# A change to a kernel

A Trainium2 kernel in raw Bass. Each change is traced through the code before it is run; then its result is given, and at the end why.

## The inputs

From the reference program:

~~~python
kernel_name = 'mk_xattn_ffn_d1_seqx_r4_57a114'
~~~

The reference program's inputs, by name, type and shape:

~~~text
x: float32 [2, 1024, 256]
ctx_1024: float32 [2, 77, 256]
mask_BxS2_if1: int32 [2, 77]
L0_xattn_W: float32 [256, 256]
L0_xattn_diagonal: float32 [256]
L0_ffn_in_proj_w: float32 [768, 256]
L0_ffn_in_proj_b: float32 [768]
L0_ffn_out_proj_w: float32 [256, 256]
L0_ffn_out_proj_b: float32 [256]
L0_ffn_ln1_g: float32 [256]
L0_ffn_ln1_b: float32 [256]
L0_ffn_ln2_g: float32 [256]
L0_ffn_ln2_b: float32 [256]
L0_ffn_wg: float32 [256, 8]
L0_ffn_w1: float32 [8, 256, 1024]
L0_ffn_b1: float32 [8, 1024]
L0_ffn_w2: float32 [8, 1024, 256]
L0_ffn_b2: float32 [8, 256]
~~~

## The kernel

This version passes the check below. Parts that the changes do not touch are left out, as marked.

~~~python
from contextlib import ExitStack
import concourse.bass as bass
from concourse import mybir
ALU = mybir.AluOpType
ACT = mybir.ActivationFunctionType
AX = mybir.AxisListType
F32 = mybir.dt.float32
BF16 = mybir.dt.bfloat16
I32 = mybir.dt.int32
P = 128
EPS = 1e-5
# ... lines 12 to 18 stand in the diff
    NJ = N // P
    T = L * NJ
    DC = D // P
    FT = FF // P
    H = 4
# ... lines 24 to 29 stand in the diff
            return ctx.enter_context(nc.sbuf_tensor(name, shape, dt))
        def sem(name):
            return ctx.enter_context(nc.semaphore(name))
# ... lines 33 to 41 stand in the diff
        shifted = sb("shifted", [P, L, S2])
        probs = sb("probs", [P, L, S2])
        probsT = sb("probsT", [S2, L * P])
        xres = sb("xres", [P, PW])
        h_sb = sb("h_sb", [P, 2, PW])
        hb = sb("hb", [P, 2, PW])
# ... lines 48 to 52 left out
        prod = sb("prod", [P, PW])
        o_sb = sb("o_sb", [P, PW])
        oT = sb("oT", [P, DC, L * P])
        r_sb = sb("r_sb", [P, PW])
        rg = sb("rg", [P, PW])
        y1 = sb("y1", [P, 2, PW])
# ... lines 59 to 64 stand in the diff
        nmax = sb("nmax", [P, L])
        esum = sb("esum", [P, L])
        rsum = sb("rsum", [P, L])
        dsc = sb("dsc", [P, L * H])
# ... lines 69 to 71 left out
        prec = sb("prec", [P, L * H])
        pr = sb("pr", [P, L * H])
        logits = sb("logits", [P, L, NJ, E])
        gmax = sb("gmax", [P, T])
# ... lines 76 to 87 stand in the diff
        slot = sb("slot", [P, T], I32)
        raw = sb("raw", [P, 5 * DC, D])
        w_raw, win_raw, wo_raw = raw[:, 0:DC, :], raw[:, DC:4 * DC, :], raw[:, 4 * DC:5 * DC, :]
        wT = sb("wT", [P, DC, D])
# ... lines 92 to 96 left out
        mask_i = sb("mask_i", [P, L * S2], I32)
        nmask = sb("nmask", [P, L, S2])
        diag_sb = sb("diag_sb", [DC, P])
        ndcol = sb("ndcol", [P, DC])
# ... lines 101 to 108 stand in the diff
        b12p = sb("b12p", [P, E * D])
        b12 = raw[:, 0:E, :].rearrange("p e d -> p (e d)")
        rows = {n: sb(f"row_{n}", [P, D]) for n in ("bq", "bv", "bo", "g1", "be1", "g2", "be2")}
        b2row = sb("b2row", [P, E * D])
        ident = sb("ident", [P, P])
        ones = sb("ones", [P, P])
        onesb = sb("onesb", [P, P], BF16)
        before = sb("before", [P, P], BF16)
# ... lines 117 to 128 stand in the diff
        s_wx, s_ctx, s_win, s_wo = sem("wx_loaded"), sem("ctx_loaded"), sem("win_loaded"), sem("wo_loaded")
# ... lines 130 to 136 stand in the diff
        s_xn, s_xnTp, s_xnT = sem("xn_ready"), sem("xnT_psum"), sem("xnT_copied")
        s_x1p, s_x1 = sem("x1rep_psum"), sem("x1rep_ready")
        s_scp, s_shift, s_probs = sem("scores_psum"), sem("shifted_ready"), sem("probs_ready")
        s_prTp, s_prT, s_attp, s_xres = sem("probsT_psum"), sem("probsT_copied"), sem("attended_psum"), sem("xres_ready")
        s_h, s_hTp, s_hT, s_hd = sem("h_ready"), sem("hT_psum"), sem("hT_copied"), sem("hdiffT_ready")
        s_qp, s_kp, s_kvd, s_qv = sem("q_v_psum"), sem("k_v_diff_psum"), sem("k_v_diff_copied"), sem("q_v_biased")
        s_pd, s_pe2, s_o = sem("score_diff_ready"), sem("pair_exp_ready"), sem("o_ready")
        s_oTp, s_oT, s_prp = sem("oT_psum"), sem("oT_copied"), sem("projected_psum")
        s_r, s_y1 = sem("r_ready"), sem("y1_ready")
        s_y1Tp, s_y1T, s_lgp, s_lg = sem("y1T_psum"), sem("y1T_copied"), sem("logits_psum"), sem("logits_copied")
        s_wTp, s_wT = sem("w1T_psum"), sem("w1T_copied")
        s_w12p, s_w12, s_bp, s_b12 = sem("w12_psum"), sem("w12_copied"), sem("b12_step"), sem("b12_accumulated")
        s_hb, s_xb, s_y1c = sem("hb_ready"), sem("xb_ready"), sem("y1_kept")
        s_ln = {n: sem(f"ln_{n}_step") for n in "xhyz"}
        s_var = {n: sem(f"var_{n}_ready") for n in "xhyz"}
        s_ve = {n: sem(f"vareps_{n}_ready") for n in "xhyz"}
# ... lines 153 to 170 stand in the diff
        def both(t):
            return t.rearrange("p (l d) -> p l d", l=L)
        @block.sync
        def _(sp):
            for l in range(L):
                sp.dma_start(x_v[:, l, 0:1, :], x_t[:, l, 0:1, :]).then_inc(s_xl0, 16)
            sp.dma_start(w_raw[:, :, :], w_x.rearrange("(c p) d -> p c d", p=P)).then_inc(s_wx, 16)
            sp.dma_start(ctx_sb[:, :, :], ctx_in.rearrange("l s d -> s l d")).then_inc(s_ctx, 16)
            sp.dma_start(w1_sb[:, 0, :, :], w1[0].rearrange("(c p) f -> p c f", p=P)).then_inc(s_w1[0], 16)
            sp.dma_start(w2_sb[:, 0, :, :], w2[0].rearrange("(t p) d -> p t d", p=P)).then_inc(s_w2[0], 16)
            for l in range(L):
                sp.dma_start(x_v[:, l, 1:2, :], x_t[:, l, 1:2, :]).then_inc(s_xl1, 16)
            sp.dma_start(win_raw[:, :, :], w_in.rearrange("(c p) d -> p c d", p=P)).then_inc(s_win, 16)
# ... lines 184 to 191 stand in the diff
                    sp.wait_ge(s_w12p, e - 1)
                    sp.dma_start(w1_sb[:, par, :, :], w1[bass.ds(e, 1)].rearrange("e (c p) f -> p (e c) f", p=P)).then_inc(s_w1[par], 16)
                    sp.wait_ge(s_b12, e - 1)
# ... lines 195 to 231 stand in the diff
                if proj:
                    rstd("y", j - 2)
# ... lines 234 to 246 stand in the diff
                    step(i * 2 + par, par, True, True, True)
# ... lines 248 to 288 stand in the diff
            copy(wT[:, :, :].rearrange("p c h -> p (c h)"), TB[:, :], s_setT)
            act.wait_ge(s_ctxT, 1)
            copy(ctxT[:, :, :].rearrange("p c s -> p (c s)"), WA[:, 0:DC * L * S2], s_setT)
            act.wait_ge(s_b1T, 1)
            copy(b1T[:, :, :].rearrange("p t e -> p (t e)"), AC[:, 0:FT * E], s_setT)
            act.activation(ndcol[:, :], AC[:, FT * E:FT * E + DC], ACT.Copy, scale=-1.0).then_inc(s_dn, 1)
# ... lines 295 to 303 left out
            def step(j, par, cross, attn, proj):
                if cross:
                    w1T_copy(j, 0)
                    w1T_copy(j, 1)
                if attn:
                    act.wait_ge(s_hTp, j)
                    copy(hT[:, :, :].rearrange("p c n -> p (c n)"), TA[:, :], s_hT)
                if cross:
                    act.wait_ge(s_xnTp, j + 1)
                    copy(xnT[:, :, :].rearrange("p c n -> p (c n)"), TB[:, :], s_xnT)
                if proj:
                    act.wait_ge(s_oTp, j - 1)
                    copy(oT[:, :, :].rearrange("p c n -> p (c n)"), TA[:, :], s_oT)
                if cross:
                    act.wait_ge(s_x1p, j + 1)
                    act.activation(x1T[:, :, :].rearrange("p c n -> p (c n)"), TB[:, :], ACT.Relu).then_inc(s_x1, 1)
                if attn:
                    act.wait_ge(s_kp, j)
                    copy(kvd[:, :], BK[:, :], s_kvd)
                if cross:
                    w1T_copy(j, 2)
                    w1T_copy(j, 3)
                    act.wait_ge(s_shift, j + 1)
                    for l in range(L):
                        last = act.activation(probs[:, l, :], shifted[:, l, :], ACT.Exp, scale=-1.0,
                                              bias=nmax[:, l:l + 1], accum_out=esum[:, l:l + 1])
                    last.then_inc(s_probs, 1)
                    act.wait_ge(s_prTp, j + 1)
                    copy(probsT[:, :], TB[0:S2, 256:512], s_prT)
                if attn:
                    act.wait_ge(s_pd, j)
                    act.activation(pe2[:, :, :], dm[:, :, :], ACT.Exp, scale=HD ** -0.5).then_inc(s_pe2, 1)
# ... lines 336 to 342 stand in the diff
            step(0, 0, True, False, False)
            step(1, 1, True, True, False)
# ... lines 345 to 354 stand in the diff
        @block.vector
        def _(dve):
            def norm_stats(n, src, j, steps, at):
                for l in range(L):
                    dve.bn_stats(st[n][:, l, :], src[:, l, :]).then_inc(s_ln[n], 1)
                dve.wait_ge(s_ln[n], j * steps + (at + L))
                dve.tensor_copy(counts[:, :], st[n][:, :, 0])
                for l in range(L):
                    last = dve.bn_aggr(mv[n][:, l, :], st[n][:, l, :])
                last.then_inc(s_var[n], 1)
# ... lines 365 to 374 stand in the diff
                    last = normed("x", xn[:, l * D:(l + 1) * D], x_sb[:, bass.ds(j * PW + l * D, D)], l)
                last.then_inc(s_xn, 1)
            def scores_shift(j):
                dve.wait_ge(s_nm, 1)
                dve.wait_ge(s_scp, j + 1)
                for l in range(L):
                    last = dve.tensor_tensor_reduce(out=shifted[:, l, :], in0=TB[:, l * S2:(l + 1) * S2], in1=nmask[:, l, :],
                                                    scale=1.0, scalar=3.0e38, op0=ALU.add, op1=ALU.min, accum_out=nmax[:, l:l + 1])
                last.then_inc(s_shift, 1)
            def cross_out(j, par):
                dve.wait_ge(s_probs, j + 1)
                dve.reciprocal(rsum[:, :], esum[:, :]).then_inc(s_ln["h"], 1)
                dve.wait_ge(s_attp, j + 1)
                if not isinstance(j, int) or j > 0:
                    dve.wait_ge(s_xb, j)
                dve.wait_ge(s_ln["h"], j * 3 + 1)
                for l in range(L):
                    dve.scalar_tensor_tensor(xres[:, l * D:(l + 1) * D], TB[:, l * D:(l + 1) * D], rsum[:, l:l + 1],
                                             x_sb[:, bass.ds(j * PW + l * D, D)], ALU.mult, ALU.add).then_inc(s_xres, 1)
# ... lines 394 to 400 left out
            def diff(j):
                dve.wait_ge(s_hT, j)
                dve.tensor_tensor(hdT[:, :, :], hT[:, :, 0:P], hT[:, :, P:2 * P], ALU.subtract).then_inc(s_hd, 1)
            NATT = 10
            def attention_a(j):
                base = (j - 1) * NATT
                dve.wait_ge(s_qp, j)
                dve.tensor_tensor(qb[:, 0:D], BQ[:, 0:D], rows["bq"][:, :], ALU.add).then_inc(s_att, 1)
                dve.tensor_tensor(qb[:, D:2 * D], BV[:, D:2 * D], rows["bq"][:, :], ALU.add).then_inc(s_att, 1)
                dve.tensor_tensor(v1b[:, :], BV[:, 0:D], rows["bv"][:, :], ALU.add).then_inc(s_qv, 1)
                dve.wait_ge(s_kvd, j)
                dve.wait_ge(s_att, base + 2)
                dve.tensor_tensor(both(prod[:, :]), both(qb[:, :]), kvd[:, 0:D].unsqueeze(1).broadcast_to([P, L, D]), ALU.mult).then_inc(s_att, 1)
                dve.wait_ge(s_att, base + 3)
                dve.tensor_reduce(dsc[:, :], prod[:, :].rearrange("p (g d) -> p g d", d=HD), AX.X, ALU.add).then_inc(s_att, 1)
                dve.wait_ge(s_att, base + 4)
                dve.tensor_scalar(dm[:, 0, :], dsc[:, :], 0.0, None, ALU.min).then_inc(s_att, 1)
                dve.tensor_scalar(dm[:, 1, :], dsc[:, :], -1.0, 0.0, ALU.mult, ALU.min).then_inc(s_pd, 1)
            def attention_b(j):
                base = (j - 1) * NATT
                dve.wait_ge(s_pe2, j)
                dve.tensor_tensor(psum2[:, :], pe2[:, 0, :], pe2[:, 1, :], ALU.add).then_inc(s_att, 1)
                dve.wait_ge(s_att, base + 6)
                dve.reciprocal(prec[:, :], psum2[:, :]).then_inc(s_att, 1)
                dve.wait_ge(s_att, base + 7)
                dve.tensor_tensor(pr[:, :], pe2[:, 0, :], prec[:, :], ALU.mult).then_inc(s_att, 1)
                dve.wait_ge(s_att, base + 8)
                for l in range(L):
                    dve.tensor_tensor(prod[:, l * D:(l + 1) * D].rearrange("p (h d) -> p h d", d=HD),
                                             kvd[:, D:2 * D].rearrange("p (h d) -> p h d", d=HD),
                                             pr[:, l * H:(l + 1) * H].unsqueeze(2).broadcast_to([P, H, HD]), ALU.mult).then_inc(s_att, 1)
                dve.wait_ge(s_att, base + 10)
                if not isinstance(j, int) or j > 1:
                    dve.wait_ge(s_oTp, j - 1)
                for l in range(L):
                    dve.tensor_tensor(o_sb[:, l * D:(l + 1) * D], prod[:, l * D:(l + 1) * D], v1b[:, :], ALU.add).then_inc(s_o, 1)
            def project(j, par):
                dve.wait_ge(s_prp, j - 1)
                dve.wait_ge(s_hb, j - 1)
                dve.tensor_tensor(r_sb[:, :], TA[:, :], hb[:, par, :], ALU.add).then_inc(s_r, 1)
                dve.wait_ge(s_r, j - 1)
                norm_stats("y", both(r_sb[:, :]), j - 2, 4, 0)
                for l in range(L):
                    dve.scalar_tensor_tensor(rg[:, l * D:(l + 1) * D], r_sb[:, l * D:(l + 1) * D], mv["y"][:, l, 0:1],
                                             rows["g1"][:, :], ALU.subtract, ALU.mult).then_inc(s_ln["y"], 1)
                dve.wait_ge(s_ln["y"], (j - 2) * 4 + 4)
# ... lines 447 to 450 left out
            def logits_copy(j):
                dve.wait_ge(s_lgp, j - 1)
                dve.tensor_copy(logits[:, :, bass.ds(j - 2, 1), :].rearrange("p l j e -> p (l j) e"),
                                BK[:, 0:L * E].rearrange("p (l e) -> p l e", l=L)).then_inc(s_lg, 1)
            def bias_sum(e, half, par):
                dve.wait_ge(s_w2[par], half * 16 + 16)
                odd = b12p[:, bass.ds(e * D, D)]
                for k in range(FT):
# ... lines 459 to 461 left out
                    else:
                        dve.wait_ge(s_bp, e * FT + (k - 1))
                        ins = dve.scalar_tensor_tensor(acc, w2_sb[:, par, k, :], b1T[:, k, bass.ds(e, 1)], acc, ALU.mult, ALU.add)
                    ins.then_inc(s_bp, 1)
                dve.wait_ge(s_bp, e * FT + FT)
                dve.tensor_tensor(odd, odd, b12t[:, :], ALU.add).then_inc(s_b12, 1)
            def step(j, half, par, cross, attn, proj, ahead):
                if attn:
                    diff(j)
                if ahead:
                    dve.wait_ge(s_xnTp, j + 1)
                    cross_in(j + 1)
                if cross:
                    bias_sum(j, half, par)
                if proj:
                    project(j, par)
                if cross:
                    scores_shift(j)
                if attn:
                    attention_a(j)
                if cross:
                    cross_out(j, par)
                if attn:
                    attention_b(j)
                if proj:
# ... lines 487 to 492 stand in the diff
            last.then_inc(s_x2n, 1)
            dve.wait_ge(s_xl1, 16 * L)
            dve.wait_ge(s_setT, 3)
            step(0, 0, 0, True, False, False, True)
            dve.wait_ge(s_rows, 16 * 7)
            dve.wait_ge(s_xlr, 16 * L)
            step(1, 0, 1, True, True, False, True)
            with dve.Fori(1, NJ // 2 - 1) as i:
                for par in range(2):
# ... lines 502 to 566 stand in the diff
                    last = pe.transpose(TB[:, c * D + h * P:c * D + (h + 1) * P], w_raw[:, h, c * P:(c + 1) * P], ident[:, :])
            last.then_inc(s_wxT, 1)
            pe.wait_ge(s_ctx, 16)
            for c in range(DC):
                for l in range(L):
                    last = pe.transpose(WA[:, (c * L + l) * S2:(c * L + l + 1) * S2], ctx_sb[:, l, c * P:(c + 1) * P], ident[0:S2, 0:S2])
            last.then_inc(s_ctxT, 1)
            pe.wait_ge(s_small, 64)
            for t in range(FT):
                last = pe.transpose(AC[:, t * E:(t + 1) * E], b1_sb[:, t * P:(t + 1) * P], ident[0:E, 0:E])
            pe.transpose(AC[:, FT * E:FT * E + DC], diag_sb[:, :], ident[0:DC, 0:DC]).then_inc(s_b1T, 1)
            pe.wait_ge(s_setT, 2)
# ... lines 579 to 595 left out
            pe.wait_ge(s_setT, 5)
            pe.wait_ge(s_y1T, 1)
            pe.wait_ge(s_lg, 1)
            pe.wait_ge(s_dn, 1)
# ... lines 600 to 616 left out
            def step(j, half, par, cross, attn, proj, attn_has_before=True):
                if cross:
                    pe.wait_ge(s_w1[par], half * 16 + 16)
# ... lines 620 to 662 left out
                if attn:
# ... lines 664 to 666 left out
                    if attn_has_before:
                        pe.wait_ge(s_lg, j - 1)
# ... lines 669 to 705 left out
                if proj:
                    pe.wait_ge(s_y1T, j)
                    if attn:
                        pe.wait_ge(s_kvd, j)
                    else:
                        pe.wait_ge(s_lg, j - 1)
                    for l in range(L):
                        for c in range(DC):
                            last = pe.matmul(BK[:, l * E:(l + 1) * E], y1T[:, c, l * P:(l + 1) * P], wg_sb[:, c, :], start=(c == 0), stop=(c == DC - 1))
                    last.then_inc(s_lgp, 1)
            step(0, 0, 0, True, False, False, False)
            step(1, 0, 1, True, True, False, False)
# ... lines 718 to 732 stand in the diff
            pe.wait_ge(s_kvd, NJ)
            for k, b in enumerate((WA, WB, BV, BK)):
                pe.matmul(b[:, :], ones[:, :], b12p[:, k * 512:(k + 1) * 512], start=True, stop=True).then_inc(s_b12p, 1)
            def slots_transposed(e):
                pe.wait_ge(s_xe[e], 16)
# ... lines 738 to 744 stand in the diff
            for e in range(E):
                if e + 1 < E:
                    slots_transposed(e + 1)
                pe.wait_ge(s_xeT, e + 1)
                if e >= 2:
                    pe.wait_ge(s_ye, e - 1)
# ... lines 751 to 754 left out
                last.then_inc(s_yep, 1)
# ... lines 756 to 758 left out
def kernel(**inputs):
# ... lines 760 to 763 left out
    arrays, args = {}, []
    for name in _INS:
        a = np.ascontiguousarray(inputs[name])
        arrays["in_" + name] = a
# ... lines 768 to 776 stand in the diff
~~~

## The check

Each version is built for the chip and then run in the instruction-level simulator with its race detector on. The run must end, and the outputs must be finite and agree with the reference within bounds. A version can fail by a data race, a semaphore race, a deadlock, NaN or inf, wrong values, a read of memory that it has not written, or a refusal by the build. The simulator fills memory that was never written with NaN and refuses most reads of bytes that still belong to an earlier tile.

## Change 1, to the kernel above

~~~diff
--- before.py
+++ after.py
@@ -12,7 +12,7 @@
 NEG = -10000.0
 K, V, Q = 0, 1, 2
 def block_kernel(nc, x, ctx_in, mask, w_x, diag, w_in, b_in, w_out, b_out, g1, be1, g2, be2,
-                 wg, w1, b1, w2, b2, out, xdisp, ydisp):
+                 wg, w1, b1, w2, b2, out, xdisp):
     L, N, D = x.shape
     S2 = ctx_in.shape[1]
     E, _, FF = w1.shape
@@ -24,6 +24,10 @@
     HD = D // H
     CAP = L * N // E
     PW = L * D
+    DW = 2 * D + 2
+    GATE, TOK = 2 * D, 2 * D + 1
+    NTOK = 2 * L * N
+    TA0 = NJ - 2
     assert L == 2 and NJ == E and DC == 2 and FT == 8 and NJ % 2 == 0 and CAP == 2 * P
     with ExitStack() as ctx:
         def sb(name, shape, dt=F32):
@@ -33,9 +37,8 @@
         def bank(name):
             return ctx.enter_context(nc.psum_tensor(name, [P, 512], F32))
         x_sb = sb("x_sb", [P, NJ * PW])
-        xb_sb = sb("xb_sb", [P, NJ * PW])
-        y1_sb = x_sb
-        yg_sb = sb("yg_sb", [P, NJ * PW])
+        disp = sb("disp", [P, T, DW])
+        disp_lj = disp[:, :, :].rearrange("p (l j) w -> p j l w", l=L)
         xn = sb("xn", [P, PW])
         xnT = sb("xnT", [P, DC, L * P])
         x1T = sb("x1T", [P, DC, L * P])
@@ -59,6 +62,11 @@
         y1T = sb("y1T", [P, DC, L * P])
         st = {n: sb(f"stats_{n}", [P, L, 6]) for n in "xhyz"}
         mv = {n: sb(f"mv_{n}", [P, L, 2]) for n in "xhyz"}
+        mvz, rsz = sb("mv_z_odd", [P, L, 2]), sb("rstd_z_odd", [P, L])
+        stb = sb("stats_base", [P, T, 6])
+        mvb = sb("mv_base", [P, T, 2])
+        veb = sb("vareps_base", [P, T])
+        rsb = sb("rstd_base", [P, T])
         ve = {n: sb(f"vareps_{n}", [P, L]) for n in "xhyz"}
         rs = {n: sb(f"rstd_{n}", [P, L]) for n in "xhyz"}
         counts = sb("counts", [P, L])
@@ -76,12 +84,12 @@
         gsh = sb("gsh", [P, T, E])
         gex = sb("gex", [P, T, E])
         gsum = sb("gsum", [P, T])
-        gate = sb("gate", [P, T])
+        tokrow = sb("tokrow", [P, T])
+        toki = sb("toki", [P, E, 2], I32)
         ismax = sb("ismax", [P, T, E])
-        rank = sb("rank", [P, T, E])
         first = sb("first", [P, T])
         hot = sb("hot", [P, T, E], BF16)
-        posh = sb("posh", [P, T, E])
+        rank = posh = sb("rank_or_place", [P, T, E])
         loc = sb("loc", [P, T])
         over = sb("over", [P, T])
         slotf = sb("slotf", [P, T])
@@ -101,8 +109,11 @@
         wg_sb = sb("wg_sb", [P, DC, E])
         b1_sb = sb("b1_sb", [E, FF])
         b1T = sb("b1T", [P, FT, E])
-        w1_sb = sb("w1_sb", [P, 2, DC, FF])
-        w2_sb = sb("w2_sb", [P, 2, FT, D])
+        slots = sb("slots", [P, E, 2, DW])
+        slots_f = slots[:, :, :, :].rearrange("p e s w -> p (e s w)")
+        WW = 2 * DC * FF
+        w1_sb = slots_f[:, 0:WW].rearrange("p (b c f) -> p b c f", b=2, c=DC)
+        w2_sb = slots_f[:, WW:2 * WW].rearrange("p (b t d) -> p b t d", b=2, t=FT)
         w1T = sb("w1T", [P, FT, D])
         w12 = sb("w12", [P, E * DC * D])
         b12t = sb("b12t", [P, D])
@@ -117,12 +128,11 @@
         rev = sb("rev", [P, E])
         epst = sb("epst", [P, L])
         mhalf = sb("mhalf", [P, L])
-        zero = yg_sb[:, 0:2048]
-        xe = w1_sb[:, :, :, :].rearrange("p a c f -> p (a c f)")
+        zero = raw[:, :, :].rearrange("p a d -> p (a d)")[:, 0:4 * DW]
         xeT = w1T[:, 0:4, :].rearrange("p (b c) n -> p b c n", b=2)
-        ye = w2_sb[:, :, :, :].rearrange("p a t d -> p (a t d)")
         zt, zg = h_sb, hb
-        zo = x_sb
+        base = x_sb
+        zo = disp[:, :, :].rearrange("p t w -> p (t w)")
         TA, TB, WA, WB, AC, BQ, BV, BK = [bank(n) for n in
                                           ("tpA", "tpB", "w1tA", "w1tB", "w12acc", "psQ", "psVQ", "psKV")]
         s_xl0, s_xl1, s_xlr = sem("x0_loaded"), sem("x1_loaded"), sem("xrest_loaded")
@@ -130,7 +140,7 @@
         s_small, s_rows, s_b2 = sem("small_loaded"), sem("rows_loaded"), sem("b2_loaded")
         s_w1 = [sem("w1_loaded0"), sem("w1_loaded1")]
         s_w2 = [sem("w2_loaded0"), sem("w2_loaded1")]
-        s_const, s_ident0, s_tri, s_zero = sem("const_ready"), sem("ident_zeroed"), sem("tri_ready"), sem("zero_ready")
+        s_const, s_ident0, s_ident, s_tri, s_zero = sem("const_ready"), sem("ident_zeroed"), sem("ident_ready"), sem("tri_ready"), sem("zero_ready")
         s_wxT, s_woT, s_winT, s_ctxT, s_b1T = [sem(n) for n in ("wxT_psum", "woT_psum", "winT_psum", "ctxT_psum", "b1T_psum")]
         s_setT = sem("setup_transposes_copied")
         s_x2, s_x2n, s_dn, s_nm = sem("x2rep_psum"), sem("x2n_ready"), sem("ndcol_ready"), sem("nmask_step")
@@ -153,18 +163,17 @@
         s_rs = {n: sem(f"rstd_{n}_ready") for n in "xhyz"}
         s_att = sem("attention_step")
         s_g, s_gsh, s_gex, s_hot, s_pos = sem("router_step"), sem("gate_shifted"), sem("gate_exp"), sem("onehot_ready"), sem("positions_psum")
-        s_slot, s_gate = sem("slots_ready"), sem("gates_ready")
-        s_b12s, s_b12p = sem("b12_parts_summed"), sem("b12_psum")
+        s_slot = sem("slots_ready")
+        s_base, s_bvar, s_bve, s_brs, s_based, s_bst = [sem(n) for n in ("base_step", "var_base_ready", "vareps_base_ready", "rstd_base_ready", "base_ready", "base_stored")]
+        s_b12p = sem("b12_psum")
         s_b12r = sem("b12_ready")
         s_zd, s_scat, s_xe = sem("dispatch_zeroed"), sem("scattered"), [sem(f"xe_loaded{e}") for e in range(E)]
         s_xeTp, s_xeT, s_yep, s_ye = sem("xeT_psum"), sem("xeT_copied"), sem("ye_psum"), sem("ye_ready")
-        s_yst = sem("ye_stored")
-        s_yg = [sem(f"yg_gathered{j}") for j in range(NJ)]
-        s_z, s_zo, s_out = sem("z_step"), sem("out_rows_ready"), sem("out_stored")
+        s_z, s_zg, s_zo, s_out = sem("z_step"), sem("zg_step"), sem("out_rows_ready"), sem("out_stored")
         x_t = x.rearrange("l (j p) d -> p l j d", p=P)
         x_v = x_sb[:, :].rearrange("p (j l d) -> p l j d", l=L, d=D)
         xe_rows = xdisp.rearrange("(e s p) d -> p e s d", s=2, p=P)
-        ye_rows = ydisp.rearrange("(e s p) d -> p e s d", s=2, p=P)
+        out_rows = out.rearrange("l n d -> (l n) d")
         block = ctx.enter_context(nc.Block())
         def pair(t, j):
             return t[:, bass.ds(j * PW, PW)].rearrange("p (l d) -> p l d", l=L)
@@ -184,8 +193,14 @@
             sp.dma_start(wo_raw[:, :, :], w_out.rearrange("(c p) d -> p c d", p=P)).then_inc(s_wo, 16)
             sp.dma_start(w1_sb[:, 1, :, :], w1[1].rearrange("(c p) f -> p c f", p=P)).then_inc(s_w1[1], 16)
             sp.dma_start(w2_sb[:, 1, :, :], w2[1].rearrange("(t p) d -> p t d", p=P)).then_inc(s_w2[1], 16)
+            for n, v in (("bq", b_in[0:D]), ("bv", b_in[2 * D:3 * D]), ("bo", b_out), ("g1", g1), ("be1", be1), ("g2", g2), ("be2", be2)):
+                sp.dma_start(rows[n][:, :], v.partition_broadcast(P)).then_inc(s_rows, 16)
             for l in range(L):
                 sp.dma_start(x_v[:, l, 2:NJ, :], x_t[:, l, 2:NJ, :]).then_inc(s_xlr, 16)
+            sp.dma_start(b2row[:, :], b2.rearrange("e d -> (e d)").partition_broadcast(P)).then_inc(s_b2, 16)
+            sp.wait_ge(s_zero, 1)
+            for q in range(4):
+                sp.dma_start(xdisp[q * CAP * 2:(q + 1) * CAP * 2].rearrange("(p r) d -> p (r d)", p=P), zero[:, :]).then_inc(s_zd, 16)
             with sp.Fori(1, NJ // 2) as i:
                 for par in range(2):
                     e = i * 2 + par
@@ -195,37 +210,38 @@
                     sp.dma_start(w2_sb[:, par, :, :], w2[bass.ds(e, 1)].rearrange("e (t p) d -> p (e t) d", p=P)).then_inc(s_w2[par], 16)
             sp.wait_ge(s_scat, 16 * T)
             for e in range(E):
-                sp.dma_start(xe[:, e * 2 * D:(e + 1) * 2 * D].rearrange("p (s d) -> p s d", s=2), xe_rows[:, e]).then_inc(s_xe[e], 16)
-            for e in range(E):
-                sp.wait_ge(s_ye, e + 1)
-                sp.dma_start(ye_rows[:, e], ye[:, e * 2 * D:(e + 1) * 2 * D].rearrange("p (s d) -> p s d", s=2)).then_inc(s_yst, 16)
-            for j in range(NJ):
-                sp.wait_ge(s_zo, j + 1)
-                sp.dma_start(out.rearrange("l (j p) d -> p l j d", p=P)[:, :, j], both(zo[:, j * PW:(j + 1) * PW])).then_inc(s_out, 16)
-            sp.wait_ge(s_out, 16 * NJ)
+                sp.dma_start(slots[:, e, :, :], xe_rows[:, e]).then_inc(s_xe[e], 16)
+            sp.wait_ge(s_out, 16 * 2 * E)
         @block.gpsimd
         def _(pool):
             pool.memset(ident[:, :], 0.0).then_inc(s_ident0, 1)
             pool.wait_ge(s_ident0, 1)
             pool.affine_select(out=ident[:, :], in_=ident[:, :], compare_op=ALU.not_equal, fill=1.0, base=0,
-                               pattern=[[-1, P]], channel_multiplier=1).then_inc(s_const, 1)
+                               pattern=[[-1, P]], channel_multiplier=1).then_inc(s_ident, 1)
             pool.memset(epst[:, :], EPS).then_inc(s_const, 1)
             pool.memset(mhalf[:, :], -0.5).then_inc(s_const, 1)
-            pool.memset(zero[:, :], 0.0).then_inc(s_zero, 1)
-            pool.memset(ones[:, :], 1.0).then_inc(s_const, 1)
-            pool.memset(onesb[:, :], 1.0).then_inc(s_const, 1)
-            pool.memset(before[:, :], 1.0).then_inc(s_tri, 1)
-            pool.wait_ge(s_tri, 1)
-            pool.affine_select(out=before[:, :], in_=before[:, :], compare_op=ALU.is_gt, fill=0.0, base=0,
-                               pattern=[[1, P]], channel_multiplier=-1).then_inc(s_const, 1)
-            for e in range(E):
-                pool.memset(rev[:, e:e + 1], float(E - e)).then_inc(s_const, 1)
-            pool.wait_ge(s_const, 6 + E)
+            pool.wait_ge(s_const, 2)
             def rstd(n, j):
                 pool.wait_ge(s_var[n], j + 1)
-                pool.tensor_tensor(ve[n][:, :], mv[n][:, :, 1], epst[:, :], ALU.add).then_inc(s_ve[n], 1)
+                src, dst = (mvz, rsz) if n == "z" and j % 2 else (mv[n], rs[n])
+                pool.tensor_tensor(ve[n][:, :], src[:, :, 1], epst[:, :], ALU.add).then_inc(s_ve[n], 1)
                 pool.wait_ge(s_ve[n], j + 1)
-                pool.tensor_tensor(rs[n][:, :], ve[n][:, :], mhalf[:, :], ALU.pow).then_inc(s_rs[n], 1)
+                pool.tensor_tensor(dst[:, :], ve[n][:, :], mhalf[:, :], ALU.pow).then_inc(s_rs[n], 1)
+            def constants():
+                pool.memset(ones[:, :], 1.0).then_inc(s_const, 1)
+                pool.memset(onesb[:, :], 1.0).then_inc(s_const, 1)
+                pool.memset(before[:, :], 1.0).then_inc(s_tri, 1)
+                pool.wait_ge(s_tri, 1)
+                pool.affine_select(out=before[:, :], in_=before[:, :], compare_op=ALU.is_gt, fill=0.0, base=0,
+                                   pattern=[[1, P]], channel_multiplier=-1).then_inc(s_const, 1)
+                for e in range(E):
+                    pool.memset(rev[:, e:e + 1], float(E - e)).then_inc(s_const, 1)
+                for t in range(T):
+                    pool.memset(tokrow[:, t:t + 1], float(t * P - NTOK)).then_inc(s_const, 1)
+            def scatter(t):
+                pool.indirect_dma_start(out=xdisp, out_offset=bass.IndirectOffsetOnAxis(ap=slot[:, t:t + 1], axis=0),
+                                        in_=disp[:, t, :], in_offset=None,
+                                        bounds_check=E * CAP - 1, oob_is_err=False).then_inc(s_scat, 16)
             def step(j, par, cross, proj, ahead):
                 if ahead:
                     rstd("x", j + 1)
@@ -234,13 +250,18 @@
                 if cross:
                     rstd("h", j)
                     pool.wait_ge(s_xres, j * L + L)
-                    pool.tensor_tensor(pair(xb_sb, j), both(xres[:, :]), rows["be2"][:, :].unsqueeze(1).broadcast_to([P, L, D]), ALU.add).then_inc(s_xb, 1)
+                    pool.tensor_tensor(disp_lj[:, bass.ds(j, 1), :, D:2 * D].rearrange("p j l d -> p (j l) d"), both(xres[:, :]),
+                                       rows["be2"][:, :].unsqueeze(1).broadcast_to([P, L, D]), ALU.add).then_inc(s_xb, 1)
                     pool.wait_ge(s_h, j + 1)
                     pool.tensor_tensor(both(hb[:, par, :]), both(h_sb[:, par % 2, :]), rows["bo"][:, :].unsqueeze(1).broadcast_to([P, L, D]), ALU.add).then_inc(s_hb, 1)
             rstd("x", 0)
+            constants()
             pool.wait_ge(s_rows, 16 * 7)
             step(0, 0, True, False, True)
-            pool.memset(yg_sb[:, 2048:], 0.0).then_inc(s_zero, 1)
+            pool.wait_ge(s_setT, 5)
+            pool.wait_ge(s_lg, 1)
+            pool.wait_ge(s_y1T, 1)
+            pool.memset(zero, 0.0).then_inc(s_zero, 1)
             step(1, 1, True, False, True)
             with pool.Fori(1, NJ // 2 - 1) as i:
                 for par in range(2):
@@ -248,41 +269,39 @@
             step(NJ - 2, 0, True, True, True)
             step(NJ - 1, 1, True, True, False)
             step(NJ, 0, False, True, False)
-            step(NJ + 1, 1, False, True, False)
-            pool.wait_ge(s_zd, 32)
+            pool.wait_ge(s_zd, 16 * 4)
+            pool.wait_ge(s_y1c, NJ - 2)
+            pool.wait_ge(s_slot, 1)
+            for t in range(TA0):
+                if t == TA0 - 2:
+                    step(NJ + 1, 1, False, True, False)
+                scatter(t)
             pool.wait_ge(s_y1c, NJ)
-            pool.wait_ge(s_slot, 1)
-            for t in range(T):
-                l, j = divmod(t, NJ)
-                pool.indirect_dma_start(out=xdisp, out_offset=bass.IndirectOffsetOnAxis(ap=slot[:, t:t + 1], axis=0),
-                                        in_=y1_sb[:, j * PW + l * D:j * PW + (l + 1) * D], in_offset=None,
-                                        bounds_check=E * CAP - 1, oob_is_err=False).then_inc(s_scat, 16)
-            pool.wait_ge(s_zero, 2)
-            pool.wait_ge(s_yst, 16 * E)
-            def gather(j):
-                for l in range(L):
-                    t = l * NJ + j
-                    pool.indirect_dma_start(out=yg_sb[:, j * PW + l * D:j * PW + (l + 1) * D], out_offset=None,
-                                            in_=ydisp, in_offset=bass.IndirectOffsetOnAxis(ap=slot[:, t:t + 1], axis=0),
-                                            bounds_check=E * CAP - 1, oob_is_err=False).then_inc(s_yg[j], 16)
-            gather(0)
-            gather(1)
-            for j in range(NJ):
-                if j + 2 < NJ:
-                    gather(j + 2)
-                rstd("z", j)
+            pool.wait_ge(s_slot, 2)
+            for t in range(TA0, T):
+                scatter(t)
+            pool.wait_ge(s_bvar, 1)
+            pool.tensor_tensor(veb[:, :], mvb[:, :, 1], epst[:, 0:1].broadcast_to([P, T]), ALU.add).then_inc(s_bve, 1)
+            pool.wait_ge(s_bve, 1)
+            pool.tensor_tensor(rsb[:, :], veb[:, :], mhalf[:, 0:1].broadcast_to([P, T]), ALU.pow).then_inc(s_brs, 1)
+            rstd("z", 0)
+            for e in range(E):
+                if e + 1 < E:
+                    rstd("z", e + 1)
+                pool.wait_ge(s_zo, e + 1)
+                if e == 0:
+                    pool.wait_ge(s_bst, 16 * NJ)
+                for s in range(2):
+                    c = (e * 2 + s) * D
+                    pool.indirect_dma_start(out=out_rows, out_offset=bass.IndirectOffsetOnAxis(ap=toki[:, e, s:s + 1], axis=0),
+                                            in_=zo[:, c:c + D], in_offset=None,
+                                            bounds_check=L * N - 1, oob_is_err=False).then_inc(s_out, 16)
         @block.scalar
         def _(act):
             act.dma_start(mask_i[:, :], mask.rearrange("l s -> (l s)").partition_broadcast(P)).then_inc(s_small, 16)
             act.dma_start(diag_sb[:, :], diag.rearrange("(c p) -> c p", p=P)).then_inc(s_small, 16)
             act.dma_start(wg_sb[:, :, :], wg.rearrange("(c p) e -> p c e", p=P)).then_inc(s_small, 16)
             act.dma_start(b1_sb[:, :], b1).then_inc(s_small, 16)
-            for n, v in (("bq", b_in[0:D]), ("bv", b_in[2 * D:3 * D]), ("bo", b_out), ("g1", g1), ("be1", be1), ("g2", g2), ("be2", be2)):
-                act.dma_start(rows[n][:, :], v.partition_broadcast(P)).then_inc(s_rows, 16)
-            act.dma_start(b2row[:, :], b2.rearrange("e d -> (e d)").partition_broadcast(P)).then_inc(s_b2, 16)
-            act.wait_ge(s_zero, 1)
-            for half in range(2):
-                act.dma_start(xdisp[half * 1024:(half + 1) * 1024].rearrange("(p r) d -> p (r d)", p=P), zero[:, :]).then_inc(s_zd, 16)
             def copy(dst, src, done):
                 act.activation(dst, src, ACT.Copy).then_inc(done, 1)
             act.wait_ge(s_wxT, 1)
@@ -336,7 +355,7 @@
                 if proj:
                     act.wait_ge(s_y1Tp, j - 1)
                     copy(y1T[:, :, :].rearrange("p c n -> p (c n)"), TA[:, :], s_y1T)
-                    copy(y1_sb[:, bass.ds((j - 2) * PW, PW)], y1[:, par, :], s_y1c)
+                    copy(disp_lj[:, bass.ds(j - 2, 1), :, 0:D].rearrange("p j l d -> p (j l) d"), both(y1[:, par, :]), s_y1c)
                 if cross:
                     act.wait_ge(s_w12p, j + 1)
                     copy(w12[:, bass.ds(j * (DC * D), DC * D)], AC[:, :], s_w12)
@@ -345,10 +364,16 @@
             with act.Fori(1, NJ // 2) as i:
                 for par in range(2):
                     step(i * 2 + par, par, True, True, True)
+            def gates(n, a, b):
+                act.wait_ge(s_gsh, n)
+                act.activation(gex[:, a:b, :], gsh[:, a:b, :], ACT.Exp).then_inc(s_gex, 1)
             step(NJ, 0, False, True, True)
+            gates(1, 0, TA0)
             step(NJ + 1, 1, False, False, True)
-            act.wait_ge(s_gsh, 1)
-            act.activation(gex[:, :, :], gsh[:, :, :], ACT.Exp).then_inc(s_gex, 1)
+            gates(2, TA0, T)
+            for j in range(NJ):
+                act.wait_ge(s_based, j + 1)
+                act.dma_start(out.rearrange("l (j p) d -> p l j d", p=P)[:, :, j], both(base[:, j * PW:(j + 1) * PW])).then_inc(s_bst, 16)
             for e in range(E):
                 act.wait_ge(s_xeTp, e + 1)
                 copy(xeT[:, e % 2, :, :].rearrange("p c n -> p (c n)"), (TA, TB)[e % 2][:, :], s_xeT)
@@ -365,10 +390,6 @@
                 dve.wait_ge(s_rs[n], j + 1)
             def normed(n, dst, src, l):
                 return dve.tensor_scalar(dst, src, mv[n][:, l, 0:1], rs[n][:, l:l + 1], ALU.subtract, ALU.mult)
-            dve.wait_ge(s_small, 64)
-            dve.tensor_scalar(nmask[:, :, :].rearrange("p l s -> p (l s)"), mask_i[:, :], 1.0, NEG, ALU.subtract, ALU.mult).then_inc(s_nm, 1)
-            dve.wait_ge(s_dn, 1)
-            dve.wait_ge(s_nm, 1)
             def cross_in(j):
                 norm_stats("x", pair(x_sb, j), j, 2, 0)
                 for l in range(L):
@@ -487,6 +508,9 @@
                     logits_copy(j)
             dve.wait_ge(s_xl0, 16 * L)
             cross_in(0)
+            dve.wait_ge(s_small, 64)
+            dve.tensor_scalar(nmask[:, :, :].rearrange("p l s -> p (l s)"), mask_i[:, :], 1.0, NEG, ALU.subtract, ALU.mult).then_inc(s_nm, 1)
+            dve.wait_ge(s_dn, 1)
             dve.wait_ge(s_x2, 1)
             for c in range(DC):
                 last = dve.tensor_scalar(x2n[:, c, :], WB[:, c * L * S2:(c + 1) * L * S2], 0.0, ndcol[:, c:c + 1], ALU.max, ALU.mult)
@@ -502,65 +526,106 @@
                     step(i * 2 + par, i, par, True, True, True, True)
             step(NJ - 2, NJ // 2 - 1, 0, True, True, True, True)
             step(NJ - 1, NJ // 2 - 1, 1, True, True, True, False)
-            step(NJ, 0, 0, False, True, True, False)
-            step(NJ + 1, 0, 1, False, False, True, False)
             n = [0]
             def then(ins):
                 n[0] += 1
                 ins.then_inc(s_g, 1)
                 dve.wait_ge(s_g, n[0])
-            lg = logits[:, :, :, :].rearrange("p l j e -> p (l j) e")
-            wide = lambda t: t.unsqueeze(2).broadcast_to([P, T, E])
-            revb = rev[:, :].unsqueeze(1).broadcast_to([P, T, E])
-            dve.wait_ge(s_lg, NJ + 1)
-            then(dve.tensor_reduce(gmax[:, :], lg, AX.X, ALU.max))
-            then(dve.tensor_tensor(ismax[:, :, :], lg, wide(gmax[:, :]), ALU.is_ge))
-            then(dve.tensor_tensor(rank[:, :, :], ismax[:, :, :], revb, ALU.mult))
-            then(dve.tensor_reduce(first[:, :], rank[:, :, :], AX.X, ALU.max))
-            dve.tensor_tensor(hot[:, :, :], revb, wide(first[:, :]), ALU.is_equal).then_inc(s_hot, 1)
-            dve.tensor_tensor(gsh[:, :, :], lg, wide(gmax[:, :]), ALU.subtract).then_inc(s_gsh, 1)
-            dve.wait_ge(s_hot, 1)
-            dve.wait_ge(s_pos, 1)
-            then(dve.tensor_tensor(posh[:, :, :], AC[:, 0:T * E].rearrange("p (t e) -> p t e", e=E), hot[:, :, :], ALU.mult))
-            then(dve.tensor_reduce(loc[:, :], posh[:, :, :], AX.X, ALU.add))
-            dve.tensor_scalar(over[:, :], loc[:, :], float(CAP), float(2 * E * CAP), ALU.is_ge, ALU.mult).then_inc(s_g, 1)
-            n[0] += 1
-            then(dve.scalar_tensor_tensor(slotf[:, :], first[:, :], -float(CAP), loc[:, :], ALU.mult, ALU.add))
-            dve.scalar_tensor_tensor(slot[:, :], slotf[:, :], float(E * CAP), over[:, :], ALU.add, ALU.add).then_inc(s_slot, 1)
-            dve.wait_ge(s_gex, 1)
-            then(dve.tensor_reduce(gsum[:, :], gex[:, :, :], AX.X, ALU.add))
-            dve.reciprocal(gate[:, :], gsum[:, :]).then_inc(s_gate, 1)
+            def route(k, a, b):
+                lg = logits[:, :, :, :].rearrange("p l j e -> p (l j) e")[:, a:b, :]
+                wide = lambda t: t.unsqueeze(2).broadcast_to([P, b - a, E])
+                revb = rev[:, :].unsqueeze(1).broadcast_to([P, b - a, E])
+                if k == 2:
+                    dve.wait_ge(s_lg, NJ + 1)
+                else:
+                    dve.wait_ge(s_const, 2 + 3 + E + T)
+                    dve.wait_ge(s_lg, NJ - 1)
+                then(dve.tensor_reduce(gmax[:, a:b], lg, AX.X, ALU.max))
+                then(dve.tensor_tensor(ismax[:, a:b, :], lg, wide(gmax[:, a:b]), ALU.is_ge))
+                dve.tensor_tensor(gsh[:, a:b, :], lg, wide(gmax[:, a:b]), ALU.subtract).then_inc(s_gsh, 1)
+                then(dve.tensor_tensor(rank[:, a:b, :], ismax[:, a:b, :], revb, ALU.mult))
+                then(dve.tensor_reduce(first[:, a:b], rank[:, a:b, :], AX.X, ALU.max))
+                dve.tensor_tensor(hot[:, a:b, :], revb, wide(first[:, a:b]), ALU.is_equal).then_inc(s_hot, 1)
+                dve.wait_ge(s_hot, k)
+                dve.wait_ge(s_gex, k)
+                then(dve.tensor_reduce(gsum[:, a:b], gex[:, a:b, :], AX.X, ALU.add))
+                dve.wait_ge(s_y1c, (NJ - 2, NJ)[k - 1])
+                then(dve.reciprocal(disp[:, a:b, GATE], gsum[:, a:b]))
+                dve.wait_ge(s_pos, k)
+                if k == 1:
+                    then(dve.tensor_scalar(disp[:, :, TOK], tokrow[:, :], AC[:, T * E:T * E + 1], None, ALU.add))
+                then(dve.tensor_tensor(posh[:, a:b, :], AC[:, a * E:b * E].rearrange("p (t e) -> p t e", e=E), hot[:, a:b, :], ALU.mult))
+                then(dve.tensor_reduce(loc[:, a:b], posh[:, a:b, :], AX.X, ALU.add))
+                dve.tensor_scalar(over[:, a:b], loc[:, a:b], float(CAP), float(2 * E * CAP), ALU.is_ge, ALU.mult).then_inc(s_g, 1)
+                n[0] += 1
+                then(dve.scalar_tensor_tensor(slotf[:, a:b], first[:, a:b], -float(CAP), loc[:, a:b], ALU.mult, ALU.add))
+                dve.scalar_tensor_tensor(slot[:, a:b], slotf[:, a:b], float(E * CAP), over[:, a:b], ALU.add, ALU.add).then_inc(s_slot, 1)
+            step(NJ, 0, 0, False, True, True, False)
+            route(1, 0, TA0)
+            step(NJ + 1, 0, 1, False, False, True, False)
+            route(2, TA0, T)
+            for t in range(T):
+                dve.bn_stats(stb[:, t, :], disp[:, t, 0:D]).then_inc(s_base, 1)
+            dve.wait_ge(s_base, T)
+            for t in range(T):
+                last = dve.bn_aggr(mvb[:, t, :], stb[:, t, :])
+            last.then_inc(s_bvar, 1)
             dve.wait_ge(s_b2, 16)
             for k, b in enumerate((WA, WB, BV, BK)):
                 dve.wait_ge(s_b12p, k + 1)
                 dve.tensor_tensor(b12[:, k * 512:(k + 1) * 512], b[:, :], b2row[:, k * 512:(k + 1) * 512], ALU.add).then_inc(s_b12r, 1)
+            for j in range(NJ):
+                for l in range(L):
+                    dve.scalar_tensor_tensor(base[:, j * PW + l * D:j * PW + (l + 1) * D], disp[:, l * NJ + j, 0:D],
+                                             mvb[:, l * NJ + j, 0:1], rows["g2"][:, :], ALU.subtract, ALU.mult).then_inc(s_base, 1)
+            dve.wait_ge(s_brs, 1)
+            for j in range(NJ):
+                dve.wait_ge(s_base, T + (j + 1) * L)
+                for l in range(L):
+                    c = j * PW + l * D
+                    last = dve.scalar_tensor_tensor(base[:, c:c + D], base[:, c:c + D], rsb[:, l * NJ + j:l * NJ + j + 1],
+                                                    disp[:, l * NJ + j, D:2 * D], ALU.mult, ALU.add)
+                last.then_inc(s_based, 1)
+            mvs = (mv["z"], mvz)
+            def expert_sum(e):
+                b = e % 2
+                dve.wait_ge(s_yep, e + 1)
+                dve.tensor_tensor(both(zt[:, b, :]), both((BV, BK)[b][:, :]),
+                                  b12[:, e * D:(e + 1) * D].unsqueeze(1).broadcast_to([P, 2, D]), ALU.add).then_inc(s_ye, 1)
+                dve.tensor_scalar(toki[:, e, :], slots[:, e, :, TOK], float(NTOK), None, ALU.add).then_inc(s_z, 1)
+                dve.wait_ge(s_ye, e + 1)
+                for s in range(2):
+                    dve.scalar_tensor_tensor(zt[:, b, s * D:(s + 1) * D], zt[:, b, s * D:(s + 1) * D], slots[:, e, s, GATE:GATE + 1],
+                                             slots[:, e, s, 0:D], ALU.mult, ALU.add).then_inc(s_z, 1)
+                dve.wait_ge(s_z, e * 3 + 3)
+                for s in range(2):
+                    dve.bn_stats(st["z"][:, s, :], zt[:, b, s * D:(s + 1) * D]).then_inc(s_ln["z"], 1)
+                dve.wait_ge(s_ln["z"], e * 2 + 2)
+                for s in range(2):
+                    last = dve.bn_aggr(mvs[b][:, s, :], st["z"][:, s, :])
+                last.then_inc(s_var["z"], 1)
+            def expert_norm(e):
+                b = e % 2
+                dve.wait_ge(s_var["z"], e + 1)
+                for s in range(2):
+                    dve.scalar_tensor_tensor(zg[:, b, s * D:(s + 1) * D], zt[:, b, s * D:(s + 1) * D], mvs[b][:, s, 0:1],
+                                             rows["g2"][:, :], ALU.subtract, ALU.mult).then_inc(s_zg, 1)
+                dve.wait_ge(s_rs["z"], e + 1)
+                dve.wait_ge(s_zg, e * 2 + 2)
+                for s in range(2):
+                    c = (e * 2 + s) * D
+                    last = dve.scalar_tensor_tensor(zo[:, c:c + D], zg[:, b, s * D:(s + 1) * D], (rs["z"], rsz)[b][:, s:s + 1],
+                                                    slots[:, e, s, D:2 * D], ALU.mult, ALU.add)
+                last.then_inc(s_zo, 1)
             dve.wait_ge(s_b12r, 4)
+            expert_sum(0)
             for e in range(E):
-                dve.wait_ge(s_yep, e + 1)
-                dve.tensor_tensor(ye[:, e * 2 * D:(e + 1) * 2 * D].rearrange("p (s d) -> p s d", s=2),
-                                  (BV, BK)[e % 2][:, :].rearrange("p (s d) -> p s d", s=2),
-                                  b12[:, e * D:(e + 1) * D].unsqueeze(1).broadcast_to([P, 2, D]), ALU.add).then_inc(s_ye, 1)
-            dve.wait_ge(s_gate, 1)
-            dve.wait_ge(s_xb, NJ)
-            for j in range(NJ):
-                b = j % 2
-                dve.wait_ge(s_yg[j], 16 * L)
-                for l in range(L):
-                    t = l * NJ + j
-                    c = j * PW + l * D
-                    dve.scalar_tensor_tensor(zt[:, b, l * D:(l + 1) * D], yg_sb[:, c:c + D], gate[:, t:t + 1], y1_sb[:, c:c + D], ALU.mult, ALU.add).then_inc(s_z, 1)
-                dve.wait_ge(s_z, j * 4 + 2)
-                norm_stats("z", both(zt[:, b, :]), j, 2, 0)
-                for l in range(L):
-                    dve.scalar_tensor_tensor(zg[:, b, l * D:(l + 1) * D], zt[:, b, l * D:(l + 1) * D], mv["z"][:, l, 0:1], rows["g2"][:, :], ALU.subtract, ALU.mult).then_inc(s_z, 1)
-                dve.wait_ge(s_z, j * 4 + 4)
-                for l in range(L):
-                    c = j * PW + l * D
-                    last = dve.scalar_tensor_tensor(zo[:, c:c + D], zg[:, b, l * D:(l + 1) * D], rs["z"][:, l:l + 1], xb_sb[:, c:c + D], ALU.mult, ALU.add)
-                last.then_inc(s_zo, 1)
+                if e + 1 < E:
+                    expert_sum(e + 1)
+                expert_norm(e)
         @block.tensor
         def _(pe):
-            pe.wait_ge(s_const, 6 + E)
+            pe.wait_ge(s_ident, 1)
             pe.wait_ge(s_wx, 16)
             for c in range(DC):
                 for h in range(DC):
@@ -718,15 +783,21 @@
             with pe.Fori(1, NJ // 2) as i:
                 for par in range(2):
                     step(i * 2 + par, i, par, True, True, True)
+            def places(k, a, b):
+                pe.wait_ge(s_hot, k)
+                if k == 1:
+                    pe.wait_ge(s_w12, NJ)
+                    pe.matmul(AC[:, T * E:T * E + 1], before[:, :], onesb[:, 0:1], start=True, stop=True)
+                pe.matmul(AC[:, a * E:b * E], before[:, :], hot[:, a:b, :].rearrange("p t e -> p (t e)"), start=True, stop=False)
+                for t in range(b - 1):
+                    f = max(t + 1, a)
+                    last = pe.matmul(AC[:, f * E:b * E].rearrange("p (t e) -> p t e", e=E), onesb[:, :],
+                                     hot[:, t:t + 1, :].broadcast_to([P, b - f, E]), start=False, stop=(t == b - 2))
+                last.then_inc(s_pos, 1)
             step(NJ, 0, 0, False, True, True)
+            places(1, 0, TA0)
             step(NJ + 1, 0, 1, False, False, True)
-            pe.wait_ge(s_hot, 1)
-            pe.wait_ge(s_w12, NJ)
-            pe.matmul(AC[:, 0:T * E], before[:, :], hot[:, :, :].rearrange("p t e -> p (t e)"), start=True, stop=False)
-            for t in range(T - 1):
-                last = pe.matmul(AC[:, (t + 1) * E:T * E].rearrange("p (t e) -> p t e", e=E), onesb[:, :],
-                                 hot[:, t:t + 1, :].broadcast_to([P, T - 1 - t, E]), start=False, stop=(t == T - 2))
-            last.then_inc(s_pos, 1)
+            places(2, TA0, T)
             pe.wait_ge(s_b12, E)
             pe.wait_ge(s_wT, 4 * E)
             pe.wait_ge(s_qv, NJ)
@@ -738,7 +809,7 @@
                 for c in range(DC):
                     for s in range(2):
                         last = pe.transpose((TA, TB)[e % 2][:, (c * 2 + s) * P:(c * 2 + s + 1) * P],
-                                            xe[:, (e * 2 + s) * D + c * P:(e * 2 + s) * D + (c + 1) * P], ident[:, :])
+                                            slots[:, e, s, c * P:(c + 1) * P], ident[:, :])
                 last.then_inc(s_xeTp, 1)
             pe.wait_ge(s_b12r, 4)
             slots_transposed(0)
@@ -768,9 +839,7 @@
         args.append(nc.dram_tensor("in_" + name, a.shape, mybir.dt.from_np(a.dtype), kind="ExternalInput").ap())
     shape = inputs["x"].shape
     args.append(nc.dram_tensor("out_x", shape, F32, kind="ExternalOutput").ap())
-    rows = [shape[0] * shape[1], shape[2]]
-    args.append(nc.dram_tensor("slots_in", rows, F32, kind="Internal").ap())
-    args.append(nc.dram_tensor("slots_out", rows, F32, kind="Internal").ap())
+    args.append(nc.dram_tensor("slot_rows", [shape[0] * shape[1], 2 * shape[2] + 2], F32, kind="Internal").ap())
     block_kernel(nc, *args)
     r = run(nc, [arrays], core_ids=[0])
     return r.results[0]["out_x"]
~~~

### Trace

1. Hunks in order.
   - Signature: `ydisp` is gone. Constants `DW`, `GATE`, `TOK`, `NTOK`, `TA0` are new.
   - `disp` replaces `xb_sb`, `yg_sb` and the y1 use of `x_sb`. `stb`, `mvb`, `veb`, `rsb`, `mvz`, `rsz`, `tokrow`, `toki` are new, and `rank`/`posh` share a buffer.
   - `slots` underlies `w1_sb`/`w2_sb`. `zero` moves into `raw`, `base = x_sb`, and `zo` is `disp`.
   - Semaphores: `s_ident`, `s_base` to `s_bst` and `s_zg` are added; the gather and ye-store ones go.
   - SP: rows, b2 and zeroing DMAs move here, and slots load per expert.
   - Pool: late constants, split scatters, base rstd, output scatter.
   - ACT: two `gates`, and base stores to `out`.
   - DVE: moved nmask, `route` twice, base rows, `expert_sum`/`expert_norm`.
   - PE: waits `s_ident`; `places` twice in AC; transposes from `slots`.
   - Host: one internal tensor `[2048, 514]`.

2. Sizes. DC=2 gives D=256; four 512-wide pieces of E*D give E=8. So NJ=8, T=16, PW=512, DW=514, GATE=512, TOK=513, NTOK=4096, TA0=6. `slots` holds 8224 floats and the weights take 2*4096=8192, which fits. `zero` is 2056 of `raw`'s 2560. `disp` and `slots` take 65792 B against 65536 B for the four removed tensors. The small buffers add 792 B and drop 576 B. Growth is 472 B; the total cannot be formed.

3. Do startup counts still match? Pool waits `s_const` 2 after epst and mhalf. `constants()` adds 1+1+1+8+16=27, total 29. DVE waits `2 + 3 + E + T` = 29. PE first needs `before`/`onesb` in `places`, behind `s_hot` 1, which DVE raises after that wait. The printed `ones` matmul is later still. PE lines left out cannot be checked for an earlier use of these constants.

4. Does `pool.memset(zero, 0.0)` overwrite `raw` while PE reads it? Pool waits `s_setT` 5, `s_lg` 1, `s_y1T` 1. PE waits the same three in setup, so they count setup copies. Three setT copies are printed, the first being w_x. The w_in and w_out transposes are 16 blocks, four banks, matching two more setT plus one each on the other two. The copies themselves are left out, but the count agrees.

5. Can SP block on `s_zero` for ever? Pool raises it after step(0). That step needs x tiles 0 and 1, the rows, w1[0] and w2[0], all issued by SP earlier. Expert 2's weights come after it and step(0) does not need them. No cycle.

6. The zero DMAs read `raw[0:2056]`, and DVE later writes `b12` in `raw[0:2048]`. What orders them? Pool waits `s_zd` 64, then at t=4 runs `step(NJ + 1...)`, giving the y rstd for index 7. DVE's project(9) consumes that rstd (its wait closes `norm_stats`) before any b12 write. This holds with that wait, which the rstd value itself requires.

7. Circular wait around the early scatter? Pool step(8) gives rstd y 6, so DVE finishes step(8) and enters `route(1, 0, 6)`. It needs `s_gex` 1 (ACT, after its step 8), `s_pos` 1 (PE, after its step 8), and `s_y1c` 6. ACT's copy in step j raises y1c to j-1, so 6 exists after step 7. `s_slot` 1 frees Pool, whose step(9) frees DVE's project(9). No cycle closes.

8. Are the route 1 logits present? t=0..5 is l=0, j=0..5. With the setup count, `s_lg` equals j after step j. The j=5 logits come in step 7, value 7 = `NJ - 1`. Route 2 waits 9. `then` counting: `over` adds one to `n`, so the wait after `slotf` covers both. `slot` therefore reads finished values.

9. AC in `places`. Column 128 comes from `before` (1 where m > k) times ones, giving m, the partition number. The next `start=True` over 0:48 clears bits only; the Trainium skill's PSUM page says data is kept. t=0..4 accumulate from f=t+1. `places(2,6,16)` starts on 48:128, then t=0..14 add at f=max(t+1,6). Each tile receives all earlier counts. DVE reads AC 0:48 before raising `s_hot` 2, and PE writes again only after that, so there is no bank collision.

10. Does a scatter meet an unfinished row? Tiles 0..5 take y1 by `s_y1c` 6, GATE and TOK by `s_slot` 1. Their xb half is covered: DVE's cross_out(7) waited `s_xb` 7. For j=7, Pool's own xb add precedes its hb add; DVE waits `s_hb` 8 in project(9), and Pool's step(9) waits on the variance that follows. Each Q7 core takes instructions in order, so hb's all-core completion covers xb. Until the experts, later ACT and DVE writes touch tiles 6 and up only.

11. Slots as a weight alias. SP waits `s_scat` 256, which needs `s_slot` 2, hence `s_pos`, after PE's last weight step and `s_w12` 8. DVE's bias_sum is also past. DVE reads `slots` without waiting `s_xe`. The chain `s_xe[e]`, transpose, `s_xeTp`, `s_xeT`, `s_yep` orders it. All 2048 DRAM rows were zeroed (4 × 512), so no load meets unwritten data.

12. Token indices. TOK is t*128+p-4096, with t=l*8+j, equal to the row of `(l n)` minus 4096. Adding 4096 restores it. An empty slot yields 4096, above the bound 2047, and is skipped. Dropped tokens keep the base row: norm of y1, times g2, plus xb, the same value as the old zero contribution.

13. Same-engine reads. `mvb` from `bn_aggr` is read by base with no DVE wait on `s_bvar`. Four b12 adds stand between; the VectorE page says one intervening op removes the stale read. `base` is reread after `s_base` 16+2(j+1), and reaches exactly that. Expert sums: `s_z` rises 3 per expert, wait e*3+3; `s_ln z` 2, wait e*2+2; `s_zg` 2, wait e*2+2. All agree.

14. Alternating statistics. Pool's rstd for e+1 overwrites the buffer read by expert_norm(e-1), and Pool already waited `s_zo` e. DVE's `mvs` rewrite follows norm(e-1), which waited `s_rs z` e, after Pool's read. BV/BK reuse: PE waits `s_ye` e-1, and DVE still raises it on the PSUM read.

15. Output. `zo` overwrites `disp` only after `s_yep`, behind all 16 scatters, and after DVE's own base reads. It reaches column 4096. Base stores and row scatters both write `out`; `pool.wait_ge(s_bst, 16 * NJ)` orders them. SP's final `s_out` wait is 256, equal to 16 scatters of 16. ACT waits for `s_based` 8 before its xeT copies; base rows need Pool's rstd, PE's b12 matmuls and SP's `b2row` load, all earlier than experts.

16. Operands. `disp_lj[:, ds(j,1), :, D:2D]` merges a size-one dim with l to [P,2,256], matching `both(...)`. The TOK write takes a [P,1] pointer scalar in PSUM on VectorE, which may read PSUM. Pool touches SBUF only. `toki` is int32, holding exact values below 2^24.

17. No fault is found. The riskiest access is `b12`/`zero` sharing `raw`, closed by `pool.wait_ge(s_zd, 16 * 4)` ahead of Pool's step(NJ+1). The second is the double write of `out`, closed by `s_bst`. Residual doubt lies in left-out setup lines and in the unformed space total. The forecast is a pass.

Verdict before the run: it passes the check (chance of passing: 82 in 100).

### Result

The version failed with a data race.

~~~text
RaceCondition: Single-core race (core 0)
READ(mv_base) without proper synchronization with prior op WRITE(mv_base) which is DVE instruction #495, but this READ is only synchronized with DVE instructions through #494.
Prior Instruction I-1602 : DVE BNStatsAggregate wait:S[base_step]>=16 out=[dt.float32@mv_base_set:[[32, 128], [1, 2]]] in=[dt.float32@stats_base_set:[[96, 128], [1, 6]]] 
Current Instruction I-1627 : DVE TensorScalarPtr out=[dt.float32@x_sb_set:[[4096, 128], [1, 256]]] in=[dt.float32@disp_set:[[8224, 128], [1, 256]], dt.float32@mv_base_set:[[32, 128], [1, 1]], dt.float32@row_g2_set:[[256, 128], [1, 256]]] op0=AluOpType.subtract reverse0=False op1=AluOpType.mult reverse1=False apply_transpose=False is_tensor_scalar_addr=False is_scalar_tensor_tensor=True is_tensor_tensor_scan=False negate_second_output=False  update:S[base_step]++1
~~~

## Trying a fix

The message sets a DVE read of `mv_base` in I-1627 against its DVE write in I-1602, instruction #495. I-1602 is the first `bn_aggr` into `mvb`, since it carries the wait `base_step` >= 16. I-1627 is the first new `base` row. DVE's last relevant wait, `dve.wait_ge(s_base, T)`, covers only the 16 `bn_stats`, through #494. The change raises `s_bvar` after the 16 aggregations, but only Pool waits for it. Step 13 saw this gap and excused it by the four b12 adds between; instruction distance is no semaphore order. DVE needs `s_bvar` 1 before its first `mvb` read. Placed after the b12 adds, one wait serves all 16 reads. `norm_stats` and `expert_norm` already wait after their aggregations; the other printed reads show no such gap.

~~~diff
--- before.py
+++ after.py
@@ -575,4 +575,5 @@
                 dve.wait_ge(s_b12p, k + 1)
                 dve.tensor_tensor(b12[:, k * 512:(k + 1) * 512], b[:, :], b2row[:, k * 512:(k + 1) * 512], ALU.add).then_inc(s_b12r, 1)
+            dve.wait_ge(s_bvar, 1)
             for j in range(NJ):
                 for l in range(L):
~~~

The last `bn_aggr` raises `s_bvar` to 1 and DVE completes its instructions in order, so the wait covers all 16 writes of `mvb`. The increment comes from an earlier DVE instruction, so no deadlock arises, and no count or buffer changes. The remaining risk is a second fault behind this one, in the `base` stores, the expert sums or the row scatters into `out`. Their printed counts and chains agree, so a pass is likely. Chance of passing: 83 in 100.

The patched version failed with a data race.

~~~text
RaceCondition: Single-core race (core 0)
WRITE(vareps_z) without proper synchronization with prior op READ(vareps_z) which is Pool instruction #122, but this WRITE is only synchronized with Pool instructions through #121.
Prior Instruction I-359 :  PL TensorTensor wait:S[vareps_z_ready]>=1 out=[dt.float32@rstd_z_set:[[2, 128], [1, 2]]] in=[dt.float32@vareps_z_set:[[2, 128], [1, 2]], dt.float32@mhalf_set:[[2, 128], [1, 2]]] op=AluOpType.pow  update:S[rstd_z_ready]++1
Current Instruction I-361 :  PL TensorTensor wait:S[var_z_ready]>=2 out=[dt.float32@vareps_z_set:[[2, 128], [1, 2]]] in=[dt.float32@mv_z_odd_set+1:[[4, 128], [2, 2]], dt.float32@epst_set:[[2, 128], [1, 2]]] op=AluOpType.add  update:S[vareps_z_ready]++1
~~~

### A second try, on top of the first

The first fault is gone: the race on `mv_base` no longer shows, and another it hid does. I-361, the `ve["z"]` write of `rstd("z", 1)` (wait `var_z_ready` >= 2), overwrites what I-359, the `ALU.pow` of `rstd("z", 0)`, reads as Pool #122. Pool's last wait before I-361 that bears on this, `s_ve` 1, covers only #121. Formerly each next variance followed a DVE wait on the preceding rstd. The change runs `expert_sum(e + 1)` before `expert_norm(e)`, so `s_var["z"]` 2 rises before any wait on `s_rs["z"]` 1. It doubled `mvz` and `rsz`, but left `ve["z"]` single. Pool needs `s_rs["z"]` at j before the new add. In the DVE expert loop, waits on later DVE increments cover the reuse of `st["z"]`, `zt` and `zg`.

~~~diff
--- before.py
+++ after.py
@@ -224,4 +224,6 @@
             def rstd(n, j):
                 pool.wait_ge(s_var[n], j + 1)
+                if n == "z" and j > 0:
+                    pool.wait_ge(s_rs[n], j)
                 src, dst = (mvz, rsz) if n == "z" and j % 2 else (mv[n], rs[n])
                 pool.tensor_tensor(ve[n][:, :], src[:, :, 1], epst[:, :], ALU.add).then_inc(s_ve[n], 1)
~~~

The pow of index j-1 raises `s_rs["z"]` to j on completion, so its read of `ve["z"]` is over before the next add. Pool issued that pow earlier, so the wait cannot deadlock. It also orders the next rstd increment after the one DVE counts. Only z, whose indices are plain integers, takes the branch. Buffer space is unchanged. The risk left is a third fault in the later experts or the output scatters, whose printed counts agree. Chance of passing: 84 in 100.

The patched version passed the check.

The run confirms that both waits together meet the check; the patched version was not run on a chip. The first wait alone removed the race on `mv_base` and left the one on `ve["z"]`; the second was not tested without the first. Each is real order and cures its fault. Pool gives up letting the add of expert e+1 start before the `pow` of expert e is complete. A second `ve["z"]`, alternating like `mvz` and `rsz`, is another place to mend. The first forecast's "printed counts and chains agree" had missed the single `ve["z"]`.

## Why change 1 failed

The deciding rule comes from the two messages: on VectorE or Pool, a read of earlier written bytes, and a write over bytes that an earlier instruction reads, each need a wait or an explicit drain that covers the earlier instruction. Queue order alone does not count there. Before the change, the wait on `s_rs` that closes `norm_stats` gave both orders.

Harm on a chip is unlikely. The Trainium skill's VectorE page measured that one intervening DVE op removes the stale `[P,1]` scalar read, and here at least four adds stand between each write of `mvb` and its read. The page calls the DRAIN unsafe for same-engine reads, so the wait is still proper.

The trace in hindsight. Step 13 went wrong. It closed the missing wait on `s_bvar` with the intervening-op measurement, which describes the chip and not the race detector. The printed code gave the contrast: `norm_stats` ends in `dve.wait_ge(s_rs[n], j + 1)`, and `expert_norm` begins with `dve.wait_ge(s_var["z"], e + 1)`, each ahead of its mean read.

Step 14 followed `mvz` and `rsz` but missed `ve["z"]`. The wait that it names, `s_zo` e, implies only `s_rs` e, the `pow` of expert e-1, and not the `pow` of expert e. The second run reported this pair, and the patched version adds `pool.wait_ge(s_rs[n], j)`. The "No fault is found" of step 17 rests on both steps and is false with them. Each Q7 core keeps its own partitions and its own order here, so chip harm is unlikely.

To carry over. When a statistics helper is unrolled into separate loops, check that a wait on the last aggregate's semaphore, or on an increment ordered after it, or an explicit drain stands before the first read, even on the same VectorE queue, and that each single scratch buffer is still read out before its next write. An intervening op may spare the chip but does not satisfy the race detector.
